# A change to a kernel

A Trainium2 kernel in raw Bass. Each change is traced through the code before it is run; then its result is given, and at the end why.

## The inputs

From the reference program:

~~~python
kernel_name = 'mk_dlrm_tower_d1_rec_r8_28bdd8'
~~~

The reference program's inputs, by name, type and shape:

~~~text
r_dense_t: float32 [512, 256]
ids: int32 [512, 26]
tbl_0: float32 [1250, 64]
tbl_1: float32 [12500, 64]
tbl_2: float32 [12500, 64]
tbl_3: float32 [1250, 64]
tbl_4: float32 [12500, 64]
tbl_5: float32 [1250, 64]
tbl_6: float32 [1250, 64]
tbl_7: float32 [1000, 64]
tbl_8: float32 [1250, 64]
tbl_9: float32 [1250, 64]
tbl_10: float32 [1000, 64]
tbl_11: float32 [1250, 64]
tbl_12: float32 [1250, 64]
tbl_13: float32 [1000, 64]
tbl_14: float32 [1000, 64]
tbl_15: float32 [125000, 64]
tbl_16: float32 [125000, 64]
tbl_17: float32 [1000, 64]
tbl_18: float32 [12500, 64]
tbl_19: float32 [1250, 64]
tbl_20: float32 [1250, 64]
tbl_21: float32 [1000, 64]
tbl_22: float32 [125000, 64]
tbl_23: float32 [12500, 64]
tbl_24: float32 [12500, 64]
tbl_25: float32 [1000, 64]
W_top1: float32 [768, 512]
b_top1: float32 [512]
W_top2: float32 [512, 256]
b_top2: float32 [256]
W_top3: float32 [256, 1]
L0_rec_Wd: float32 [128, 256]
L0_rec_gd: float32 [128]
L0_rec_bd: float32 [128]
L0_rec_Ws: float32 [128, 64]
L0_rec_gs: float32 [128]
L0_rec_bs: float32 [128]
L0_rec_Wsi: float32 [32, 26]
L0_rec_gsi: float32 [32]
L0_rec_bsi: float32 [32]
L0_rec_Wl: float32 [512, 528]
L0_rec_gl: float32 [512]
L0_rec_bl: float32 [512]
~~~

## The kernel

This version passes the check below. Parts that the changes do not touch are left out, as marked.

~~~python
from contextlib import ExitStack
import numpy as np
import concourse.bass as bass
from concourse import mybir
ALU = mybir.AluOpType
ACT = mybir.ActivationFunctionType
AX_X = mybir.AxisListType.X
F32 = mybir.dt.float32
BF16 = mybir.dt.bfloat16
I32 = mybir.dt.int32
P = 128
EPS = 1e-5
B = 512
NF = 26
D = 64
E = 128
PR = 32
DENSE = 256
OUT = 512
KEPT = 384
H1 = 512
H2 = 256
GROUP = 128
NG = B // GROUP
TILES = GROUP * NF // P
PAIRS = TILES // 2
HALF = TILES // 2
QS = 16
QUARTERS = GROUP // QS
BLOCKS = QUARTERS // 2
QUAD = 4 * D
ITEMS = 2 * PR + 3
SLOTS = QS // 4
NB = GROUP // 4
KC = PR // 8
ROW_ONE, ROW_S, ROW_XS = 32, 64, 96
ROWS_X = ROW_XS + 1
def span(k):
    return P * k // NF, (P * k + P - 1) // NF
SPANS = [span(k)[1] - span(k)[0] + 1 for k in range(HALF)]
AT = [sum(SPANS[:k]) for k in range(HALF)]
NSPAN = sum(SPANS)
def pieces(k):
    lo, hi = span(k)
    out = []
    for c in range(BLOCKS):
        a, b = max(lo, QS * c), min(hi, QS * c + QS - 1)
        if a <= b:
            out.append((c, (a - QS * c) * PR, (b - a + 1) * PR, (AT[k] + a - lo) * PR))
    return out
LAST_PAIR = [(QS * NF * (c + 1) - 1) // P for c in range(BLOCKS)]
FIRST_PAIR = [QS * NF * c // P for c in range(BLOCKS)]
STEPS = NG * PAIRS
QUADS = STEPS // 2
QUADS_AHEAD = 3
TICKS = 4
END = 190
def pairs_at(tick, lag, n=STEPS):
    k, rest = divmod(tick - lag, TICKS)
    return [k] if rest == 0 and 0 <= k < n else []
def quads_at(tick, lag):
    return [k // 2 for k in pairs_at(tick, lag) if k % 2 == 0]
def blocks_at(tick, lag):
    return [BLOCKS * (k // PAIRS) + c for k in pairs_at(tick, lag) for c in range(BLOCKS) if LAST_PAIR[c] == k % PAIRS]
def groups_at(tick, lag, n=NG):
    return [g for g in range(n) if TICKS * PAIRS * (g + 1) + lag == tick]
def gram_entry(p, k):
    i, c = p % PR, KC * (p // PR) + k
    return None if i == c else (i, c) if i > c else (PR - 1 - i, PR - 1 - c)
STACKING = 16 * 4 * 4
ACT_PARTS = [(1, 1), (1, 2), (1, 3), (3, 2), (3, 3)]
POOL_PARTS = [(2, 0), (2, 1), (2, 2), (2, 3)]
DVE_PARTS = [(a, r) for a in range(4) for r in range(4) if (a, r) not in ACT_PARTS + POOL_PARTS]
EARLY = NB // 2
NTU, NPC = 2, 2
def wait_if_any(eng, semaphore, value):
    if value > 0:
        eng.wait_ge(semaphore, value)
def dlrm_tower(nc, t):
    ctx = ExitStack()
    with ctx:
        def sb(name, shape, dt=F32):
            return ctx.enter_context(nc.sbuf_tensor(name, shape, dt))
        def pb(name, shape):
            return ctx.enter_context(nc.psum_tensor(name, shape, F32))
        def sem(name):
            return ctx.enter_context(nc.semaphore(name))
# ... lines 88 to 102 left out
        T = sb("T", [P, GROUP // 2, ITEMS])
# ... lines 104 to 107 left out
        f_bn = sb("f_bn", [P, 6])
        f_mv = sb("f_mv", [P, 2])
        f_sd = sb("f_sd", [P, 1])
        f_r = sb("f_r", [P, 1])
        znorm = sb("znorm", [P, KEPT])
        zT = sb("zT", [P, KEPT // P, GROUP])
        h1 = sb("h1", [P, H1 // P, GROUP])
        h2 = sb("h2", [P, H2 // P, GROUP])
        y_row = sb("y_row", [1, B])
        wbd = sb("wbd", [P, NSPAN, PR])
        proj_w = sb("proj_w", [P, P + E])
        ident = proj_w[:, 0:P]
        wsT = proj_w[:, P:]
# ... lines 121 to 140 left out
        denseT = sb("denseT", [P, DENSE // P, B])
# ... lines 142 to 148 left out
        wl = sb("wl", [P, KC, OUT])
# ... lines 150 to 152 left out
        gg = sb("gg", [P, 4, KC])
# ... lines 154 to 160 left out
        w1 = sb("w1", [P, (KEPT + DENSE) // P, H1])
        b1 = sb("b1", [P, H1 // P])
# ... lines 163 to 168 left out
        TU = [pb(f"tu{i}", [P, 512]) for i in range(NTU)]
        PC = [pb(f"pc{i}", [P, QS, PR]) for i in range(NPC)]
        PY = [pb(f"py{i}", [P, QS, PR]) for i in range(2)]
        PZ = pb("pz", [P, 512])
        PZv = PZ[:, 0:SLOTS * ITEMS].rearrange("p (b c) -> p c b", c=ITEMS)
        PF = pb("pf", [P, 512])
        l_ids = sem("l_ids")
        l_proj = sem("l_proj")
# ... lines 177 to 179 left out
        l_late = sem("l_late")
# ... lines 181 to 192 left out
        m1_done = sem("m1_done")
        m2_done = sem("m2_done")
        m3_done = sem("m3_done")
        x_done = sem("x_done")
        sc_done = sem("sc_done")
        sc_ready = sem("sc_ready")
        xs_done = sem("xs_done")
        xt_done = sem("xt_done")
        w5_done = sem("w5_done")
        embT_ready = sem("embT_ready")
        wc_ready = sem("wc_ready")
        mbd_ready = sem("mbd_ready")
        u_sd_ready = sem("u_sd_ready")
        cs_ready = sem("cs_ready")
        ysq_ready = sem("ysq_ready")
        y_sd_ready = sem("y_sd_ready")
# ... lines 209 to 212 left out
        h1_ready = sem("h1_ready")
        h2_ready = sem("h2_ready")
        y_ready = sem("y_ready")
        x_ms_ready = sem("x_ms_ready")
        xT_ready = sem("xT_ready")
        x_sd_ready = sem("x_sd_ready")
        xs_ready = sem("xs_ready")
        zx_xs_ready = sem("zx_xs_ready")
        wl5_ready = sem("wl5_ready")
        dve_setup = sem("dve_setup")
        wsT_ready = sem("wsT_ready")
        wbd_ready = sem("wbd_ready")
        wsi_ready = sem("wsi_ready")
        wd_ready = sem("wd_ready")
        bias_ready = sem("bias_ready")
        x_r_ready = sem("x_r_ready")
        x_rows_ready = sem("x_rows_ready")
        wl_ready = sem("wl_ready")
        fold_ready = sem("fold_ready")
# ... lines 232 to 238 left out
        y_r_ready = sem("y_r_ready")
        T_ready = sem("T_ready")
        f_bn_ready = sem("f_bn_ready")
        f_mv_ready = sem("f_mv_ready")
        f_r_ready = sem("f_r_ready")
        znorm_ready = sem("znorm_ready")
        stacked = [sem(f"stacked{i}") for i in range(2)]
        late_stacked = sem("late_stacked")
        linear_ready = sem("linear_ready")
        turned = sem("turned")
        merged = sem("merged")
        stored = sem("stored")
        def f_bank(g):
            return PF if g < NG - 1 else PY[0][:, :, :].rearrange("p b c -> p (b c)")
        def folded(g, a, r, columns):
            at = PR * (a % 2) + KC * r
            of = gram[PR * a:PR * a + PR, g % 2, at:at + KC, columns]
            row, k, column = of.ap
            return bass.AP(of.tensor, of.offset, [row, (NB * (PR - KC - 2 * KC * r), 2), k, column])
        def layer1(g, m):
            return PF[:, P * m:P * m + P] if g < NG - 1 else [*TU, *(c[:, :, :].rearrange("p b c -> p (b c)") for c in PC)][m][:, 0:P]
        def layer2(g, m):
            return PF[:, P * m:P * m + P] if g < NG - 1 else [PF, PZ][m][:, 0:P]
        def layer3(g):
            return PF[0:1, 0:GROUP] if g < NG - 1 else TU[0][0:1, 0:GROUP]
        block = ctx.enter_context(nc.Block())
        @block.sync
        def _(sp):
            sp.dma_start(index_parts[:, :], t["index_parts"]).then_inc(l_ids, 16)
            sp.dma_start(proj_w[:, :], t["proj_w"]).then_inc(l_proj, 16)
            sp.dma_start(bias9[:, 0:E], t["bs"].partition_broadcast(P)).then_inc(l_nine, 16)
            sp.dma_start(sel9[:, :, :], t["sel9"]).then_inc(l_nine, 16)
            sp.wait_ge(gathered[0], 32)
            for dst, src in ((wl, "wl"), (wlx, "wlx"), (gb, "gb"), (sel, "sel"), (gbsi, "gbsi"), (mask, "mask"),
                             (glbl, "glbl"), (w1, "w1"), (b1, "b1"), (w2, "w2"), (b2, "b2"), (w3, "w3")):
                sp.dma_start(dst[tuple(slice(None) for _ in dst.shape)], t[src]).then_inc(l_late, 16)
            def stack(g, samples):
                sp.wait_ge(gram_ready, g * QUARTERS + samples.stop // SLOTS)
                wait_if_any(sp, f_done, g - 1)
                for a in range(4):
                    for r in range(4):
                        sp.dma_start(z[g % 2][PR * r:PR * r + PR, :, a, :, samples], folded(g, a, r, samples)).then_inc(stacked[g % 2], 16)
# ... lines 281 to 286 left out
        def _(pool):
# ... lines 288 to 291 left out
            def gather(pairs):
                for pair in pairs:
                    g, j = divmod(pair, PAIRS)
                    if pair % 2 == 0:
                        wait_if_any(pool, t_done, pair // 2 + 1 - QUADS_AHEAD)
                    for half in range(2):
                        pool.indirect_dma_start(
                            emb[:, 2 * pair + half, :], None, t["tables"],
                            bass.IndirectOffsetOnAxis(ap=rows_at[:, 2 * g + half, j:j + 1], axis=0),
                        ).then_inc(gathered[pair], 16)
            pool.tensor_tensor(rows_at[:, :, :], ids.rearrange("p (h k) -> p h k", k=HALF),
                               bases.unsqueeze(1).to_broadcast([P, NG * TILES // HALF, HALF]),
                               ALU.add).then_inc(rows_ready, 1)
            pool.wait_ge(rows_ready, 1)
            gather(range(6))
# ... lines 307 to 326 left out
        def _(pe):
            def transposes(i):
                for half in range(2):
                    pe.wait_ge(gathered[2 * i + half], 32)
                    if half == 0:
                        wait_if_any(pe, multiplied, i + 1 - NTU)
                    mm = pe.transpose(TU[i % NTU][:, P * half:P * half + P],
                                      emb[:, 4 * i + 2 * half:4 * i + 2 * half + 2, :].rearrange("p t d -> p (t d)"), ident)
                mm.then_inc(t_done, 1)
            def spread_products(i):
                pe.wait_ge(embT_ready, i + 1)
                for half in range(2):
                    mm = pe.matmul(TU[i % NTU][:, QUAD + P * half:QUAD + P * half + P],
                                   embT[:, i % 2, P * half:P * half + P], mbd[:, :], start=True, stop=True)
                mm.then_inc(v_done, 1)
            def combine(step):
                g, j = divmod(step, PAIRS)
                pe.wait_ge(scaled, (g * PAIRS + j) // 2 + 1)
                if g == 0:
                    pe.wait_ge(wbd_ready, j + 1)
                of = emb[:, 2 * (g * PAIRS + j):2 * (g * PAIRS + j) + 2, :].rearrange("p t d -> p (t d)")
                for c, col, n, at in pieces(j):
                    m = BLOCKS * g + c
                    first = j == FIRST_PAIR[c]
                    if first:
                        wait_if_any(pe, cs_ready, m + 1 - NPC)
                    mm = pe.matmul(PC[m % NPC][:, :, :].rearrange("p b c -> p (b c)")[:, col:col + n], of,
                                   wbd[:, :, :].rearrange("p b c -> p (b c)")[:, at:at + n],
                                   start=first, stop=col + n == QS * PR, skip_group_check=True)
                    if j == LAST_PAIR[c]:
                        mm.then_inc(c_done, 1)
            def project(m):
                pe.wait_ge(cs_ready, m + 1)
                wait_if_any(pe, T_ready, 2 * m)
                if m == 0:
                    pe.wait_ge(bias_ready, 1)
                    pe.wait_ge(wg_ready, 1)
                for half in range(2):
                    at = slice(D * half, D * half + D)
                    pe.matmul(PY[half][:, :, :].rearrange("p b c -> p (b c)"), bias_l[at, :],
                              bias_r[at, :, :].rearrange("p b c -> p (b c)"),
                              start=True, stop=False, skip_group_check=True)
                for half in range(2):
                    at = slice(D * half, D * half + D)
                    mm = pe.matmul(PY[half][:, :, :].rearrange("p b c -> p (b c)"), wg[at, :],
                                   cs[at, m % 2, :, :].rearrange("p b c -> p (b c)"),
                                   start=False, stop=True, skip_group_check=True)
                mm.then_inc(y_done, 1)
            def gram_products(m, half):
                pe.wait_ge(T_ready, 2 * m + half + 1)
                if m % BLOCKS == 0 and half == 0:
                    pe.wait_ge(xcol_ready, m // BLOCKS + 1)
                wait_if_any(pe, gram_ready, 2 * m + half)
                at = QS // 2 * (2 * (m % BLOCKS) + half)
                for b in range(SLOTS):
                    for h in range(2):
                        of = T[:, at + 2 * b + h, :]
                        mm = pe.matmul(PZ[2 * PR * h:2 * PR * h + 2 * PR, ITEMS * b:ITEMS * (b + 1)],
                                       of[:, 0:2 * PR], of, start=True, stop=True)
                mm.then_inc(z_done, 1)
            def flat_layer(g, k):
                if k == 0:
                    pe.wait_ge(merged, g + 1)
                    pe.wait_ge(zx_xs_ready, g + 1)
                    if g < NG - 1:
                        wait_if_any(pe, y_ready, g)
                    if g == 0:
                        pe.wait_ge(wl5_ready, 1)
                        pe.wait_ge(wl_ready, KC)
                if k < KC:
                    pe.matmul(f_bank(g)[:, :], zm[g % 2][:, k, :, :].rearrange("p a b -> p (a b)"), wl[:, k, :],
                              start=(k == 0), stop=False)
                else:
                    pe.wait_ge(linear_ready, g + 1)
                    pe.matmul(f_bank(g)[:, :], zx[g % 2][0:ROWS_X, :, :].rearrange("p a b -> p (a b)"), wl5[0:ROWS_X, :],
                              start=False, stop=True).then_inc(f_done, 1)
            def z_transposes(g):
                pe.wait_ge(znorm_ready, g + 1)
                for c in range(KEPT // P):
                    mm = pe.transpose(f_bank(g)[:, P * c:P * c + P], znorm[:, P * c:P * c + P], ident)
                mm.then_inc(tz_done, 1)
            def mlp1(g, m):
                pe.wait_ge(zT_ready, g + 1)
                for c in (3, 4, 0, 1, 2):
                    rhs = zT[:, c, :] if c < 3 else denseT[:, c - 3, GROUP * g:GROUP * (g + 1)]
                    mm = pe.matmul(layer1(g, m), w1[:, c, P * m:P * m + P], rhs, start=(c == 3), stop=(c == 2))
                mm.then_inc(m1_done, 1)
            def mlp1_dense(g, m):
                for c in (3, 4):
                    pe.matmul(layer1(g, m), w1[:, c, P * m:P * m + P], denseT[:, c - 3, GROUP * g:GROUP * (g + 1)],
                              start=(c == 3), stop=False)
            def mlp1_rest(g, m):
                pe.wait_ge(zT_ready, g + 1)
                for c in range(3):
                    mm = pe.matmul(layer1(g, m), w1[:, c, P * m:P * m + P], zT[:, c, :], start=False, stop=(c == 2))
                mm.then_inc(m1_done, 1)
            def mlp2(g):
                if g < NG - 1:
                    pe.wait_ge(h1_ready, (g + 1) * (H1 // P))
                    for m in range(H2 // P):
                        for c in range(H1 // P):
                            mm = pe.matmul(layer2(g, m), w2[:, c, P * m:P * m + P], h1[:, c, :],
                                           start=(c == 0), stop=(c == H1 // P - 1))
                else:
                    pe.wait_ge(y_ready, g)
                    for c in range(H1 // P):
                        pe.wait_ge(h1_ready, g * (H1 // P) + c + 1)
                        for m in range(H2 // P):
                            mm = pe.matmul(layer2(g, m), w2[:, c, P * m:P * m + P], h1[:, c, :],
                                           start=(c == 0), stop=(c == H1 // P - 1))
                mm.then_inc(m2_done, 1)
            def mlp3(g):
                pe.wait_ge(h2_ready, g + 1)
                for c in range(H2 // P):
                    mm = pe.matmul(layer3(g), w3[:, c:c + 1], h2[:, c, :],
                                   start=(c == 0), stop=(c == H2 // P - 1))
                mm.then_inc(m3_done, 1)
            def bias_sums():
                pe.wait_ge(consts_ready, 2)
                pe.wait_ge(wsi_ready, 1)
                pe.matmul(PZ[:, 0:PR], ones[0:NF, :], wsi_rows[0:NF, 0, :], start=True, stop=True).then_inc(sc_done, 1)
            def spread_matrix():
                pe.wait_ge(l_proj, 16)
                pe.wait_ge(wsT_ready, 1)
                pe.transpose(TU[1][:, 0:P], wsT, ident).then_inc(wc_done, 1)
                pe.wait_ge(wc_ready, 1)
                pe.matmul(TU[1][:, P:2 * P], wc[:, :], wc[:, :], start=True, stop=True).then_inc(m_done, 1)
            def x_projected():
                pe.wait_ge(wd_ready, 1)
                pe.wait_ge(l_dense, 32)
                for g in range(NG):
                    for c in range(DENSE // P):
                        mm = pe.matmul(PF[:, E * g:E * g + E], denseT[:, c, GROUP * g:GROUP * (g + 1)], wdT[:, c, :],
                                       start=(c == 0), stop=(c == DENSE // P - 1))
                mm.then_inc(x_done, 1)
            def x_transposes():
                pe.wait_ge(x_rows_ready, 1)
                for g in range(NG):
                    mm = pe.transpose(PF[:, GROUP * g:GROUP * (g + 1)], x_rows[:, g, :], ident)
                mm.then_inc(xt_done, 1)
            def x_sums():
                pe.wait_ge(xT_ready, 1)
                pe.matmul(PF[0:1, :], ones[:, 0:1], xT[:, :], start=True, stop=True).then_inc(xs_done, 1)
            def folded_weights():
                pe.wait_ge(fold_ready, 1)
                pe.wait_ge(xs_ready, 1)
                for k in range(KC):
                    pe.matmul(PF[0:ROWS_X, :], fold[:, k, :], wl[:, k, :], start=(k == 0), stop=False)
                pe.matmul(PF[0:ROWS_X, :], foldx[:, :], wlx[:, :], start=False, stop=True).then_inc(w5_done, 1)
            bias_sums()
            x_projected()
            spread_matrix()
            x_transposes()
            transposes(0)
            spread_products(0)
            transposes(1)
            for tick in range(END):
                for g in groups_at(tick, 59, NG - 2):
                    mlp1(g, 1)
                for m in blocks_at(tick, 16):
                    gram_products(m, 0)
                for g in groups_at(tick, 41, NG - 2):
                    flat_layer(g, 1)
                for g in groups_at(tick, 34, NG - 2):
                    flat_layer(g, 0)
                for g in groups_at(tick, 75, NG - 2):
                    mlp2(g)
                for i in quads_at(tick, -8):
                    spread_products(i)
                if tick == 4:
                    x_sums()
                for m in blocks_at(tick, 4):
                    project(m)
                for step in pairs_at(tick, 1):
                    combine(step)
                for m in blocks_at(tick, 19):
                    gram_products(m, 1)
                for g in groups_at(tick, 68, NG - 2):
                    mlp1(g, 3)
                for g in groups_at(tick, 41, NG - 2):
                    flat_layer(g, 2)
                for g in groups_at(tick, 46, NG - 2):
                    flat_layer(g, 3)
                for g in groups_at(tick, 53, NG - 2):
                    z_transposes(g)
                if tick == 19:
                    folded_weights()
                for g in groups_at(tick, 66, NG - 2):
                    mlp1(g, 2)
                for g in groups_at(tick, 47, NG - 2):
                    flat_layer(g, 4)
                for i in quads_at(tick, -13):
                    transposes(i)
                for g in groups_at(tick, 80, NG - 2):
                    mlp3(g)
                for g in groups_at(tick, 58, NG - 2):
                    mlp1(g, 0)
            last = NG - 1
            end = BLOCKS * NG - 1
            flat_layer(last - 1, 0)
            combine(STEPS - 4)
            spread_products(QUADS - 1)
# ... lines 529 to 562 left out
        def _(act):
            act.dma_start(comb_w[:, :], t["comb_w"]).then_inc(l_comb, 16)
            act.dma_start(wdT[:, :, :], t["wdT"]).then_inc(l_dense, 16)
            act.dma_start(denseT[:, :, :], t["denseT"]).then_inc(l_dense, 16)
            def spread_matrix():
                act.wait_ge(wc_done, 1)
                act.activation(wc[:, :], TU[1][:, 0:P], ACT.Copy, scale=float(E) ** -0.5).then_inc(wc_ready, 1)
                act.wait_ge(m_done, 1)
                act.wait_ge(consts_ready, 3)
                act.activation(mbd[0:D, 0:D], TU[1][0:D, P:P + D], ACT.Copy)
                act.activation(mbd[D:P, D:P], TU[1][D:P, P + D:2 * P], ACT.Copy).then_inc(mbd_ready, 1)
            def embT_copy(i):
                act.wait_ge(t_done, i + 1)
                act.activation(embT[:, i % 2, :], TU[i % NTU][:, 0:QUAD], ACT.Copy).then_inc(embT_ready, 1)
            def u_spread(i):
                act.wait_ge(u_ms_ready, i + 1)
                act.activation(u_sd[:, i % 2, :], u_ms[:, i % 2, :], ACT.Sqrt).then_inc(u_sd_ready, 1)
            def c_copy(m):
                act.wait_ge(c_done, m + 1)
                wait_if_any(act, y_done, m - 1)
                act.activation(cs[:, m % 2, :, :], PC[m % NPC][:, :, :], ACT.Copy).then_inc(cs_ready, 1)
            def y_square(m):
                act.wait_ge(y_done, m + 1)
                for half in range(2):
                    act.activation(ysq[:, half, :, :], PY[half][:, :, :], ACT.Square,
                                   scale=float(PR) ** -0.5).then_inc(ysq_ready, 1)
            def y_spread(m):
                act.wait_ge(y_ms_ready, 2 * m + 2)
                act.activation(y_sd[:, m % 2, :, :], y_ms[:, m % 2, :, :], ACT.Sqrt, bias=eps[:, :]).then_inc(y_sd_ready, 1)
            def gram_copy(m, half):
                g, q = m // BLOCKS, 2 * (m % BLOCKS) + half
                act.wait_ge(z_done, 2 * m + half + 1)
                wait_if_any(act, stacked[g % 2], STACKING * (g // 2))
                act.activation(gram[:, g % 2, :, SLOTS * q:SLOTS * (q + 1)], PZv,
                               ACT.Copy).then_inc(gram_ready, 1)
            def x_columns(g):
                wait_if_any(act, z_done, g * QUARTERS)
                act.activation(T[:, :, 2 * PR:2 * PR + 2].rearrange("p (b h) s -> p b h s", h=2),
                               xT[:, GROUP * g:GROUP * (g + 1)].rearrange("p (h s b) -> p b h s", h=2, s=2), ACT.Copy).then_inc(xcol_ready, 1)
            def x_sums_copy(g):
                act.wait_ge(consts_ready, 10)
                act.wait_ge(xs_ready, 1)
                wait_if_any(act, f_done, g - 1)
                act.activation(zx[g % 2][ROW_XS:ROW_XS + 1, :, :].rearrange("p a b -> p (a b)"),
                               xs[ROW_XS:ROW_XS + 1, g, :, :].rearrange("p a b -> p (a b)"),
                               ACT.Copy).then_inc(zx_xs_ready, 1)
            def f_spread(g):
                act.wait_ge(f_mv_ready, g + 1)
                act.activation(f_sd[:, :], f_mv[:, 1:2], ACT.Sqrt, bias=eps[:, :]).then_inc(f_sd_ready, 1)
            def z_scaled(g):
                act.wait_ge(l_late, 16 * 12)
                act.wait_ge(tz_done, g + 1)
                for c in range(KEPT // P):
                    a = act.activation(zT[:, c, :], f_bank(g)[:, P * c:P * c + P], ACT.Identity, scale=glbl[:, 0, c:c + 1], bias=glbl[:, 1, c:c + 1])
                a.then_inc(zT_ready, 1)
            def h1_relu(g):
                if g < NG - 1:
                    act.wait_ge(m1_done, (g + 1) * (H1 // P))
                for m in range(H1 // P):
                    if g == NG - 1:
                        act.wait_ge(m1_done, g * (H1 // P) + m + 1)
                    act.activation(h1[:, m, :], layer1(g, m), ACT.Relu, bias=b1[:, m:m + 1]).then_inc(h1_ready, 1)
            def h2_relu(g):
                act.wait_ge(m2_done, g + 1)
                for m in range(H2 // P):
                    a = act.activation(h2[:, m, :], layer2(g, m), ACT.Relu, bias=b2[:, m:m + 1])
                a.then_inc(h2_ready, 1)
            def y_copy(g):
                act.wait_ge(m3_done, g + 1)
                act.activation(y_row[0:1, GROUP * g:GROUP * (g + 1)], layer3(g),
                               ACT.Copy).then_inc(y_ready, 1)
            def xs_copy():
                act.wait_ge(xs_done, 1)
                act.activation(xs[ROW_XS:ROW_XS + 1, :, :, :].rearrange("p g a b -> p (g a b)"), PF[0:1, :],
                               ACT.Copy).then_inc(xs_ready, 1)
            def wl5_copy():
                act.wait_ge(w5_done, 1)
                act.activation(wl5[0:ROWS_X, :], PF[0:ROWS_X, :], ACT.Copy).then_inc(wl5_ready, 1)
            def late_stack(g, samples):
                act.wait_ge(gram_ready, QUARTERS * (g + 1))
                for a, r in ACT_PARTS:
                    i = act.activation(z[g % 2][PR * r:PR * r + PR, :, a, :, samples], folded(g, a, r, samples), ACT.Copy)
                i.then_inc(late_stacked, 1)
            def x_spread():
                act.wait_ge(x_done, 1)
                for g in range(NG):
                    a = act.activation(xsq[:, g, :], PF[:, E * g:E * g + E], ACT.Square, scale=float(E) ** -0.5,
                                       accum_out=x_ms[:, g:g + 1])
                a.then_inc(x_ms_ready, 1)
                act.wait_ge(x_ms_ready, 1)
                act.activation(x_sd[:, :], x_ms[:, :], ACT.Sqrt, bias=eps[:, :]).then_inc(x_sd_ready, 1)
            def x_scaled():
                act.wait_ge(xt_done, 1)
                act.activation(xT[:, :], PF[:, :], ACT.Identity, scale=gdbd[:, 0:1],
                               bias=gdbd[:, 1:2]).then_inc(xT_ready, 1)
            act.wait_ge(consts_ready, 2)
            act.activation(warm[:, :], eps[:, :], ACT.Sqrt)
            spread_matrix()
            x_spread()
            x_scaled()
            embT_copy(0)
            u_spread(0)
            embT_copy(1)
            for tick in range(END):
                for m in blocks_at(tick, 5):
                    y_square(m)
                for g in groups_at(tick, 49, NG - 2):
                    f_spread(g)
                for g in groups_at(tick, -48, NG - 1):
                    x_sums_copy(g)
# ... lines 673 to 678 left out
                for m in blocks_at(tick, 0):
                    c_copy(m)
                for g in groups_at(tick, -30):
                    x_columns(g)
                if tick == 38:
                    wl5_copy()
                if tick == 1:
                    xs_copy()
                for i in quads_at(tick, -12):
                    embT_copy(i)
                for i in quads_at(tick, -6):
                    u_spread(i)
                for m in blocks_at(tick, 7):
# ... lines 692 to 726 left out
        def _(dve):
            steps = [0]
            def chain(ins):
                steps[0] += 1
                ins.then_inc(dve_setup, 1)
                dve.wait_ge(dve_setup, steps[0])
            def bias_parts():
                dve.wait_ge(l_nine, 32)
                dve.wait_ge(l_comb, 16)
                dve.wait_ge(sc_done, 1)
                chain(dve.tensor_copy(bias9[:, E:], PZ[:, 0:PR]))
                chain(dve.tensor_copy(part[:, 0, :], bias9[:, :]))
                chain(dve.tensor_tensor(rest[:, 0, :], bias9[:, :], part[:, 0, :], ALU.subtract))
                chain(dve.tensor_copy(part[:, 1, :], rest[:, 0, :]))
                chain(dve.tensor_tensor(rest[:, 1, :], rest[:, 0, :], part[:, 1, :], ALU.subtract))
                chain(dve.tensor_copy(part[:, 2, :], rest[:, 1, :]))
                chain(dve.tensor_tensor(chosen[:, :, :], part[:, :, :], sel9[:, :, :], ALU.mult))
                chain(dve.tensor_reduce(acc9[:, :], chosen[:, :, :].rearrange("p i w -> p w i"), AX_X, ALU.add))
                chain(dve.tensor_copy(bias_l[:, :], acc9[:, 0:E]))
                dve.tensor_copy(bias_r[:, :, :], acc9[:, E:].unsqueeze(1).to_broadcast([P, QS, PR])).then_inc(bias_ready, 1)
            def place(k):
                if k == 0:
                    dve.wait_ge(wsi_ready, 1)
                n = SPANS[k]
                dve.tensor_tensor(wbd[:, AT[k]:AT[k] + n, :], wsi_rows[:, k, :].unsqueeze(1).to_broadcast([P, n, PR]),
                                  in_span[:, AT[k]:AT[k] + n].unsqueeze(2).to_broadcast([P, n, PR]),
                                  ALU.mult).then_inc(wbd_ready, 1)
            def x_normalised():
                dve.wait_ge(x_sd_ready, 1)
                dve.reciprocal(x_r[:, :], x_sd[:, :]).then_inc(x_r_ready, 1)
                dve.wait_ge(x_r_ready, 1)
                dve.tensor_tensor(x_rows[:, :, :], PF[:, :].rearrange("p (g e) -> p g e", e=E),
                                  x_r[:, :].unsqueeze(2).to_broadcast([P, NG, E]), ALU.mult).then_inc(x_rows_ready, 1)
            def fold_weights():
                dve.wait_ge(l_late, 16 * 12)
                dve.wait_ge(consts_ready, 10)
                ga, gB, ba, bB = (gb[:, i, :] for i in range(4))
# ... lines 764 to 770 left out
                chain(dve.tensor_tensor(to, sel[:, 0, :, :], gg[:, 1, :].unsqueeze(2).to_broadcast([P, KC, PR]), ALU.mult))
                chain(dve.tensor_tensor(to, to, fold_b[:, :, :], ALU.add))
                chain(dve.tensor_scalar(fold[:, :, ROW_ONE:ROW_ONE + 1], gg[:, 3, :].unsqueeze(2), float(E), None,
                                        ALU.mult))
                chain(dve.tensor_scalar(foldx[:, 0:PR], ident[0:PR, 0:PR], gbsi[:, 0:1], None, ALU.mult))
                dve.tensor_copy(foldx[:, ROW_XS:ROW_XS + 1], gbsi[:, 1:2]).then_inc(fold_ready, 1)
            def scale_wl(k):
                dve.wait_ge(w5_done, 1)
                dve.tensor_scalar(wl[:, k, :], wl[:, k, :], gg[:, 0, k:k + 1], None, ALU.mult).then_inc(wl_ready, 1)
            def centre_ws():
                dve.wait_ge(l_proj, 16)
                chain(dve.tensor_reduce(ws_m[:, :], wsT, AX_X, ALU.add))
                chain(dve.tensor_scalar(ws_m[:, :], ws_m[:, :], -1.0 / E, None, ALU.mult))
                dve.tensor_tensor(wsT, wsT, ws_m[:, :].to_broadcast([P, E]), ALU.add).then_inc(wsT_ready, 1)
            def centre_wsi():
                dve.wait_ge(l_comb, 16)
                chain(dve.tensor_reduce(wsi_m[:, :], wsi_rows, AX_X, ALU.add))
                chain(dve.tensor_scalar(wsi_m[:, :], wsi_m[:, :], -1.0 / PR, None, ALU.mult))
                dve.tensor_tensor(wsi_rows, wsi_rows, wsi_m[:, :].unsqueeze(2).to_broadcast([P, HALF, PR]),
                                  ALU.add).then_inc(wsi_ready, 1)
            def centre_wd():
                dve.wait_ge(l_dense, 32)
                chain(dve.tensor_reduce(wd_m[:, :], wdT[:, :, :], AX_X, ALU.add))
                chain(dve.tensor_scalar(wd_m[:, :], wd_m[:, :], -1.0 / E, None, ALU.mult))
                dve.tensor_tensor(wdT[:, :, :], wdT[:, :, :], wd_m[:, :].unsqueeze(2).to_broadcast([P, DENSE // P, E]),
                                  ALU.add).then_inc(wd_ready, 1)
            def gamma_weights():
                dve.wait_ge(wsT_ready, 1)
                dve.tensor_tensor(wg[:, :], wsT, gs_b, ALU.mult).then_inc(wg_ready, 1)
            def u_sums(i):
                dve.wait_ge(v_done, i + 1)
                dve.tensor_tensor(prod[:, i % 2, :], TU[i % NTU][:, QUAD:2 * QUAD],
                                  emb[:, 4 * i:4 * i + 4, :].rearrange("p t d -> p (t d)"), ALU.mult).then_inc(multiplied, 1)
                dve.wait_ge(multiplied, i + 1)
                dve.tensor_reduce(u_sum[:, i % 2, :], prod[:, i % 2, :].rearrange("p (t d) -> p t d", d=D), AX_X,
                                  ALU.add).then_inc(u_sum_ready, 1)
                dve.wait_ge(u_sum_ready, i + 1)
                dve.tensor_scalar(u_ms[:, i % 2, :], u_sum[:, i % 2, :], 0.0, EPS, ALU.max, ALU.add).then_inc(u_ms_ready, 1)
            def scale_rows(i):
                dve.wait_ge(u_sd_ready, i + 1)
                dve.reciprocal(u_r[:, i % 2, :], u_sd[:, i % 2, :]).then_inc(u_r_ready, 1)
                dve.wait_ge(u_r_ready, i + 1)
                rows = emb[:, 4 * i:4 * i + 4, :]
                dve.tensor_tensor(rows, rows, u_r[:, i % 2, :].unsqueeze(2).to_broadcast([P, 4, D]),
                                  ALU.mult).then_inc(scaled, 1)
            def y_sums(m):
                for half in range(2):
                    dve.wait_ge(ysq_ready, 2 * m + half + 1)
                    dve.tensor_reduce(y_ms[:, m % 2, half, :], ysq[:, half, :, :], AX_X, ALU.add).then_inc(y_ms_ready, 1)
            def normalise(m):
                dve.wait_ge(y_sd_ready, m + 1)
                dve.reciprocal(y_r[:, m % 2, :, :], y_sd[:, m % 2, :, :]).then_inc(y_r_ready, 1)
                dve.wait_ge(y_r_ready, m + 1)
                at = QS * (m % BLOCKS)
                for half in range(2):
                    to = T[:, at + QS // 2 * half:at + QS // 2 * (half + 1), 0:2 * PR].rearrange("p b (s c) -> p b s c", s=2)
                    dve.tensor_tensor(to, PY[half][:, :, :].rearrange("p (b s) c -> p b s c", s=2),
                                      y_r[:, m % 2, half, :].rearrange("p (b s) -> p b s", s=2).unsqueeze(3)
                                      .to_broadcast([P, QS // 2, 2, PR]), ALU.mult).then_inc(T_ready, 1)
            def merge(g):
                if g < NG - 1:
                    dve.wait_ge(stacked[g % 2], STACKING * (g // 2 + 1))
                else:
                    dve.wait_ge(late_stacked, 3)
                dve.stream_shuffle(zm[g % 2][:, ::-1, :, :].rearrange("p k a b -> p a k b"), z[g % 2][:, 1, :, :, :],
                                   [PR - 1 - i for i in range(PR)]).then_inc(turned, 1)
                dve.wait_ge(turned, g + 1)
                dve.copy_predicated(zm[g % 2][:, :, :, :], mask[:, :].unsqueeze(2).unsqueeze(3).to_broadcast([P, KC, 4, NB]),
                                    z[g % 2][:, 0, :, :, :].rearrange("p a k b -> p k a b")).then_inc(merged, 1)
            def late_stack(g, samples):
                dve.wait_ge(gram_ready, QUARTERS * (g + 1))
                for a, r in DVE_PARTS:
                    i = dve.tensor_copy(z[g % 2][PR * r:PR * r + PR, :, a, :, samples], folded(g, a, r, samples))
                i.then_inc(late_stacked, 1)
            def z_stats(g):
                dve.wait_ge(f_done, g + 1)
                dve.bn_stats(f_bn[:, :], f_bank(g)[:, :]).then_inc(f_bn_ready, 1)
                dve.wait_ge(f_bn_ready, g + 1)
                dve.bn_aggr(f_mv[:, :], f_bn[:, :]).then_inc(f_mv_ready, 1)
            def z_normalised(g):
                dve.wait_ge(f_sd_ready, g + 1)
                dve.reciprocal(f_r[:, :], f_sd[:, :]).then_inc(f_r_ready, 1)
                dve.wait_ge(f_r_ready, g + 1)
                dve.tensor_scalar(znorm[:, :], f_bank(g)[:, 0:KEPT], f_mv[:, 0:1], f_r[:, :],
                                  ALU.subtract, ALU.mult).then_inc(znorm_ready, 1)
            def linear_features(g, a):
                if a == 0:
                    dve.wait_ge(gram_ready, (g + 1) * QUARTERS)
                    wait_if_any(dve, f_done, g - 1)
                of = gram[PR * a:PR * a + PR, g % 2, :, :]
                dve.tensor_copy(zx[g % 2][0:PR, a, :], of[:, 2 * PR + a % 2, :])
                i = dve.tensor_copy(zx[g % 2][ROW_S:ROW_S + PR, a, :], of[:, ITEMS - 1, :])
                if a == 3:
                    i.then_inc(linear_ready, 1)
            centre_wsi()
            centre_wd()
            centre_ws()
            bias_parts()
            gamma_weights()
            place(0)
            x_normalised()
            u_sums(0)
            place(1)
            scale_rows(0)
            place(2)
            u_sums(1)
            for tick in range(END):
                for g in groups_at(tick, 27, NG - 1):
                    merge(g)
                if tick == 9:
                    fold_weights()
                for g in groups_at(tick, 49, NG - 2):
                    z_normalised(g)
# ... lines 884 to 891 left out
                for g in groups_at(tick, 22, NG - 1):
                    linear_features(g, 1)
                for i in quads_at(tick, -9):
                    u_sums(i)
                for i in quads_at(tick, -5):
                    scale_rows(i)
                for k in pairs_at(tick, 64, KC):
                    scale_wl(k)
                for k in pairs_at(tick, -11, HALF):
                    place(k)
                for m in blocks_at(tick, 6):
                    y_sums(m)
                for g in groups_at(tick, 21, NG - 1):
                    linear_features(g, 0)
            last = NG - 1
# ... lines 907 to 912 left out
            z_stats(last - 1)
            z_normalised(last - 1)
            y_sums(end)
            normalise(end)
            late_stack(last, slice(EARLY, NB))
            merge(last)
            for k in range(4):
                linear_features(last, k)
            z_stats(last)
            z_normalised(last)
def layouts(inputs):
    f32 = np.float32
    a = {k: np.asarray(v) for k, v in inputs.items()}
# ... lines 926 to 929 left out
    half, c, b, s = np.meshgrid(np.arange(2), np.arange(BLOCKS), np.arange(SLOTS), np.arange(4), indexing="ij")
# ... lines 931 to 940 left out
    out["comb_w"] = np.concatenate([wsi_rows.reshape(P, HALF * PR), in_span, np.tile(a["L0_rec_gs"], (P, 1)),
# ... lines 942 to 950 left out
    wl = np.zeros((P, KC, OUT), f32)
# ... lines 952 to 967 left out
    w1 = np.concatenate([a["W_top1"][:KEPT], a["W_top1"][OUT:]], axis=0)
# ... lines 969 to 974 left out
def kernel(**inputs):
    import concourse.bacc as bacc
    from concourse.bass_utils import run_bass_kernel_spmd
    nc = bacc.Bacc("TRN2", target_bir_lowering=False, num_devices=1)
    arrays = {f"{k}_dram": v for k, v in layouts(inputs).items()}
    t = {k[:-5]: nc.dram_tensor(k, v.shape, mybir.dt.from_np(v.dtype), kind="ExternalInput").ap()
         for k, v in arrays.items()}
    t["out"] = nc.dram_tensor("y_dram", (B, 1), F32, kind="ExternalOutput").ap()
    dlrm_tower(nc, t)
    r = run_bass_kernel_spmd(nc, [arrays], core_ids=[0])
    return r.results[0]["y_dram"]
~~~

## The check

Each version is built for the chip and then run in the instruction-level simulator with its race detector on. The run must end, and the outputs must be finite and agree with the reference within bounds. A version can fail by a data race, a semaphore race, a deadlock, NaN or inf, wrong values, a read of memory that it has not written, or a refusal by the build. The simulator fills memory that was never written with NaN and refuses most reads of bytes that still belong to an earlier tile.

## Change 1, to the kernel above

~~~diff
--- before.py
+++ after.py
@@ -54,7 +54,7 @@
 QUADS = STEPS // 2
 QUADS_AHEAD = 3
 TICKS = 4
-END = 190
+START, END = -24, 190
 def pairs_at(tick, lag, n=STEPS):
     k, rest = divmod(tick - lag, TICKS)
     return [k] if rest == 0 and 0 <= k < n else []
@@ -111,6 +111,7 @@
         f_r = sb("f_r", [P, 1])
         znorm = sb("znorm", [P, KEPT])
         zT = sb("zT", [P, KEPT // P, GROUP])
+        dense1 = sb("dense1", [P, H1 // P, (NG - 1) * GROUP])
         h1 = sb("h1", [P, H1 // P, GROUP])
         h2 = sb("h2", [P, H2 // P, GROUP])
         y_row = sb("y_row", [1, B])
@@ -199,6 +200,7 @@
         xs_done = sem("xs_done")
         xt_done = sem("xt_done")
         w5_done = sem("w5_done")
+        d1_done = sem("d1_done")
         embT_ready = sem("embT_ready")
         wc_ready = sem("wc_ready")
         mbd_ready = sem("mbd_ready")
@@ -219,6 +221,7 @@
         xs_ready = sem("xs_ready")
         zx_xs_ready = sem("zx_xs_ready")
         wl5_ready = sem("wl5_ready")
+        d1_ready = sem("d1_ready")
         dve_setup = sem("dve_setup")
         wsT_ready = sem("wsT_ready")
         wbd_ready = sem("wbd_ready")
@@ -242,6 +245,7 @@
         f_mv_ready = sem("f_mv_ready")
         f_r_ready = sem("f_r_ready")
         znorm_ready = sem("znorm_ready")
+        h1_sum_ready = sem("h1_sum_ready")
         stacked = [sem(f"stacked{i}") for i in range(2)]
         late_stacked = sem("late_stacked")
         linear_ready = sem("linear_ready")
@@ -330,11 +334,17 @@
                     pe.wait_ge(gathered[2 * i + half], 32)
                     if half == 0:
                         wait_if_any(pe, multiplied, i + 1 - NTU)
+                    if half == 0 and i == 0:
+                        pe.wait_ge(l_proj, 16)
+                    if half == 0 and i == 1:
+                        pe.wait_ge(mbd_ready, 1)
                     mm = pe.transpose(TU[i % NTU][:, P * half:P * half + P],
                                       emb[:, 4 * i + 2 * half:4 * i + 2 * half + 2, :].rearrange("p t d -> p (t d)"), ident)
                 mm.then_inc(t_done, 1)
             def spread_products(i):
                 pe.wait_ge(embT_ready, i + 1)
+                if i == 0:
+                    pe.wait_ge(mbd_ready, 1)
                 for half in range(2):
                     mm = pe.matmul(TU[i % NTU][:, QUAD + P * half:QUAD + P * half + P],
                                    embT[:, i % 2, P * half:P * half + P], mbd[:, :], start=True, stop=True)
@@ -391,6 +401,7 @@
                     if g < NG - 1:
                         wait_if_any(pe, y_ready, g)
                     if g == 0:
+                        pe.wait_ge(d1_ready, H1 // P)
                         pe.wait_ge(wl5_ready, 1)
                         pe.wait_ge(wl_ready, KC)
                 if k < KC:
@@ -405,12 +416,21 @@
                 for c in range(KEPT // P):
                     mm = pe.transpose(f_bank(g)[:, P * c:P * c + P], znorm[:, P * c:P * c + P], ident)
                 mm.then_inc(tz_done, 1)
+            def dense_layer(m):
+                if m == 0:
+                    pe.wait_ge(l_late, 16 * 12)
+                    pe.wait_ge(wl5_ready, 1)
+                wait_if_any(pe, d1_ready, m)
+                for c in range(DENSE // P):
+                    mm = pe.matmul(PF[:, 0:(NG - 1) * GROUP], w1[:, 3 + c, P * m:P * m + P], denseT[:, c, 0:(NG - 1) * GROUP],
+                                   start=(c == 0), stop=(c == DENSE // P - 1))
+                mm.then_inc(d1_done, 1)
             def mlp1(g, m):
                 pe.wait_ge(zT_ready, g + 1)
-                for c in (3, 4, 0, 1, 2):
-                    rhs = zT[:, c, :] if c < 3 else denseT[:, c - 3, GROUP * g:GROUP * (g + 1)]
-                    mm = pe.matmul(layer1(g, m), w1[:, c, P * m:P * m + P], rhs, start=(c == 3), stop=(c == 2))
-                mm.then_inc(m1_done, 1)
+                for c in range(3):
+                    mm = pe.matmul(layer1(g, m), w1[:, c, P * m:P * m + P], zT[:, c, :], start=(c == 0), stop=(c == 2))
+                if m == H1 // P - 1:
+                    mm.then_inc(m1_done, 1)
             def mlp1_dense(g, m):
                 for c in (3, 4):
                     pe.matmul(layer1(g, m), w1[:, c, P * m:P * m + P], denseT[:, c - 3, GROUP * g:GROUP * (g + 1)],
@@ -422,7 +442,7 @@
                 mm.then_inc(m1_done, 1)
             def mlp2(g):
                 if g < NG - 1:
-                    pe.wait_ge(h1_ready, (g + 1) * (H1 // P))
+                    pe.wait_ge(h1_ready, g + 1)
                     for m in range(H2 // P):
                         for c in range(H1 // P):
                             mm = pe.matmul(layer2(g, m), w2[:, c, P * m:P * m + P], h1[:, c, :],
@@ -430,7 +450,7 @@
                 else:
                     pe.wait_ge(y_ready, g)
                     for c in range(H1 // P):
-                        pe.wait_ge(h1_ready, g * (H1 // P) + c + 1)
+                        pe.wait_ge(h1_ready, g + c + 1)
                         for m in range(H2 // P):
                             mm = pe.matmul(layer2(g, m), w2[:, c, P * m:P * m + P], h1[:, c, :],
                                            start=(c == 0), stop=(c == H1 // P - 1))
@@ -473,14 +493,17 @@
                 for k in range(KC):
                     pe.matmul(PF[0:ROWS_X, :], fold[:, k, :], wl[:, k, :], start=(k == 0), stop=False)
                 pe.matmul(PF[0:ROWS_X, :], foldx[:, :], wlx[:, :], start=False, stop=True).then_inc(w5_done, 1)
-            bias_sums()
-            x_projected()
-            spread_matrix()
-            x_transposes()
-            transposes(0)
-            spread_products(0)
-            transposes(1)
-            for tick in range(END):
+            for tick in range(START, END):
+                if tick == -22:
+                    bias_sums()
+                if tick == -21:
+                    spread_matrix()
+                if tick == -3:
+                    x_projected()
+                if tick == 0:
+                    x_transposes()
+                for m in pairs_at(tick, 44, H1 // P):
+                    dense_layer(m)
                 for g in groups_at(tick, 59, NG - 2):
                     mlp1(g, 1)
                 for m in blocks_at(tick, 16):
@@ -501,7 +524,7 @@
                     combine(step)
                 for m in blocks_at(tick, 19):
                     gram_products(m, 1)
-                for g in groups_at(tick, 68, NG - 2):
+                for g in groups_at(tick, 63, NG - 2):
                     mlp1(g, 3)
                 for g in groups_at(tick, 41, NG - 2):
                     flat_layer(g, 2)
@@ -511,7 +534,7 @@
                     z_transposes(g)
                 if tick == 19:
                     folded_weights()
-                for g in groups_at(tick, 66, NG - 2):
+                for g in groups_at(tick, 61, NG - 2):
                     mlp1(g, 2)
                 for g in groups_at(tick, 47, NG - 2):
                     flat_layer(g, 4)
@@ -519,7 +542,7 @@
                     transposes(i)
                 for g in groups_at(tick, 80, NG - 2):
                     mlp3(g)
-                for g in groups_at(tick, 58, NG - 2):
+                for g in groups_at(tick, 57, NG - 2):
                     mlp1(g, 0)
             last = NG - 1
             end = BLOCKS * NG - 1
@@ -615,13 +638,23 @@
                 for c in range(KEPT // P):
                     a = act.activation(zT[:, c, :], f_bank(g)[:, P * c:P * c + P], ACT.Identity, scale=glbl[:, 0, c:c + 1], bias=glbl[:, 1, c:c + 1])
                 a.then_inc(zT_ready, 1)
+            def dense_copy(m):
+                if m == 0:
+                    act.wait_ge(l_late, 16 * 12)
+                act.wait_ge(d1_done, m + 1)
+                act.activation(dense1[:, m, :], PF[:, 0:(NG - 1) * GROUP], ACT.Identity, bias=b1[:, m:m + 1]).then_inc(d1_ready, 1)
             def h1_relu(g):
                 if g < NG - 1:
-                    act.wait_ge(m1_done, (g + 1) * (H1 // P))
-                for m in range(H1 // P):
-                    if g == NG - 1:
-                        act.wait_ge(m1_done, g * (H1 // P) + m + 1)
-                    act.activation(h1[:, m, :], layer1(g, m), ACT.Relu, bias=b1[:, m:m + 1]).then_inc(h1_ready, 1)
+                    act.wait_ge(h1_sum_ready, g + 1)
+                    act.activation(h1[:, :, :], h1[:, :, :], ACT.Relu).then_inc(h1_ready, 1)
+                else:
+                    for m in range(H1 // P):
+                        act.wait_ge(m1_done, g + m + 1)
+                        act.activation(h1[:, m, :], layer1(g, m), ACT.Relu, bias=b1[:, m:m + 1]).then_inc(h1_ready, 1)
+            def scale_wl(k):
+                act.wait_ge(w5_done, 1)
+                act.wait_ge(fold_ready, 1)
+                act.activation(wl[:, k, :], wl[:, k, :], ACT.Copy, scale=gg[:, 0, k:k + 1]).then_inc(wl_ready, 1)
             def h2_relu(g):
                 act.wait_ge(m2_done, g + 1)
                 for m in range(H2 // P):
@@ -657,13 +690,17 @@
                                bias=gdbd[:, 1:2]).then_inc(xT_ready, 1)
             act.wait_ge(consts_ready, 2)
             act.activation(warm[:, :], eps[:, :], ACT.Sqrt)
-            spread_matrix()
-            x_spread()
-            x_scaled()
-            embT_copy(0)
-            u_spread(0)
-            embT_copy(1)
-            for tick in range(END):
+            for tick in range(START, END):
+                if tick == -21:
+                    spread_matrix()
+                if tick == -2:
+                    x_spread()
+                if tick == 1:
+                    x_scaled()
+                for m in pairs_at(tick, 44, H1 // P):
+                    dense_copy(m)
+                for k in pairs_at(tick, 64, KC):
+                    scale_wl(k)
                 for m in blocks_at(tick, 5):
                     y_square(m)
                 for g in groups_at(tick, 49, NG - 2):
@@ -682,7 +719,7 @@
                     x_columns(g)
                 if tick == 38:
                     wl5_copy()
-                if tick == 1:
+                if tick == 5:
                     xs_copy()
                 for i in quads_at(tick, -12):
                     embT_copy(i)
@@ -774,9 +811,12 @@
                                         ALU.mult))
                 chain(dve.tensor_scalar(foldx[:, 0:PR], ident[0:PR, 0:PR], gbsi[:, 0:1], None, ALU.mult))
                 dve.tensor_copy(foldx[:, ROW_XS:ROW_XS + 1], gbsi[:, 1:2]).then_inc(fold_ready, 1)
-            def scale_wl(k):
-                dve.wait_ge(w5_done, 1)
-                dve.tensor_scalar(wl[:, k, :], wl[:, k, :], gg[:, 0, k:k + 1], None, ALU.mult).then_inc(wl_ready, 1)
+            def first_layer_sums(g):
+                dve.wait_ge(m1_done, g + 1)
+                dve.wait_ge(d1_ready, H1 // P)
+                wait_if_any(dve, m2_done, g)
+                dve.tensor_tensor(h1[:, :, :], PF[:, :].rearrange("p (m b) -> p m b", b=GROUP),
+                                  dense1[:, :, GROUP * g:GROUP * (g + 1)], ALU.add).then_inc(h1_sum_ready, 1)
             def centre_ws():
                 dve.wait_ge(l_proj, 16)
                 chain(dve.tensor_reduce(ws_m[:, :], wsT, AX_X, ALU.add))
@@ -862,19 +902,21 @@
                 i = dve.tensor_copy(zx[g % 2][ROW_S:ROW_S + PR, a, :], of[:, ITEMS - 1, :])
                 if a == 3:
                     i.then_inc(linear_ready, 1)
-            centre_wsi()
-            centre_wd()
-            centre_ws()
-            bias_parts()
-            gamma_weights()
-            place(0)
-            x_normalised()
-            u_sums(0)
-            place(1)
-            scale_rows(0)
-            place(2)
-            u_sums(1)
-            for tick in range(END):
+            for tick in range(START, END):
+                if tick == -23:
+                    centre_ws()
+                if tick == -22:
+                    centre_wsi()
+                if tick == -15:
+                    bias_parts()
+                if tick == -14:
+                    gamma_weights()
+                if tick == -13:
+                    centre_wd()
+                if tick == -1:
+                    x_normalised()
+                for g in groups_at(tick, 69, NG - 2):
+                    first_layer_sums(g)
                 for g in groups_at(tick, 27, NG - 1):
                     merge(g)
                 if tick == 9:
@@ -895,9 +937,7 @@
                     u_sums(i)
                 for i in quads_at(tick, -5):
                     scale_rows(i)
-                for k in pairs_at(tick, 64, KC):
-                    scale_wl(k)
-                for k in pairs_at(tick, -11, HALF):
+                for k in pairs_at(tick, -12, HALF):
                     place(k)
                 for m in blocks_at(tick, 6):
                     y_sums(m)
@@ -916,6 +956,7 @@
             normalise(end)
             late_stack(last, slice(EARLY, NB))
             merge(last)
+            first_layer_sums(last - 1)
             for k in range(4):
                 linear_features(last, k)
             z_stats(last)
~~~

### Trace

1. The diff in order.
 - `START, END = -24, 190`: the PE, ACT and DVE tick loops begin at -24.
 - `dense1`: SBUF, 4 × 384 fp32, 6144 bytes per partition. New semaphores are `d1_done`, `d1_ready` and `h1_sum_ready`.
 - `transposes` gains waits on `l_proj` (i=0) and `mbd_ready` (i=1); `spread_products(0)` gains `mbd_ready`.
 - `flat_layer(0,0)` gains `d1_ready >= 4`.
 - `dense_layer(m)` is a new PE step into `PF[:, 0:384]`.
 - `mlp1` drops its dense part and increments `m1_done` only at m=3.
 - `mlp2` thresholds on `h1_ready` are renumbered.
 - The PE prelude moves to ticks -22, -21, -3 and 0; `mlp1` lags become 57, 59, 61, 63.
 - ACT gains `dense_copy` and `scale_wl`, and `h1_relu` is rewritten. Its prelude moves into the loop, and `xs_copy` moves from tick 1 to tick 5.
 - DVE loses `scale_wl` and gains `first_layer_sums`. Its prelude moves into the loop, and `place` has lag -12.

2. Constants: TILES = 128·26/128 = 26, PAIRS = 13, TICKS = 4, so a group spans 52 ticks. KC = 4, NG = 4. Growth of `dense1` is 6 KiB per partition; the total cannot be formed because many allocations are left out.

3. Do the removed prelude calls still run exactly once? `quads_at(tick, -13)` gives `transposes(0)` at -13, `(1)` at -5 and `(2)` at 3. `spread_products` has lag -8: quads 0, 1, 2 at -8, 0, 8. `embT_copy` (lag -12) runs at -12, -4, 4; `u_spread` at -6, 2; `u_sums` at -9, -1; `scale_rows` at -5, 3. `place(0..12)` runs at -12 to 36. Each index appears once.

4. Do the start-up writes to TU[1] remain ordered? `spread_matrix` uses TU[1], with ACT copying it to `wc` and then to `mbd`. `transposes(1)` overwrites TU[1]; its `pe.wait_ge(mbd_ready, 1)` comes after both ACT reads. `spread_products(0)` reads `mbd` after the same wait. `ident` is read at tick -13 after `l_proj >= 16`. Closed by these waits.

5. Does the early part deadlock? DVE: `centre_ws` (-23), `centre_wsi` (-22), `bias_parts` (-15, needs `sc_done` from `bias_sums` at -22, which needs `wsi_ready`), then `centre_wd` (-13). At -9 `u_sums(0)` waits on `v_done`, which PE issues at -8 after `embT_ready` (ACT -12) and `mbd_ready`. PE at -3 waits on `wd_ready`, already issued. ACT `x_spread` at -2 needs `x_done`, DVE `x_normalised` at -1 needs `x_sd_ready`, PE `x_transposes` at 0 needs `x_rows_ready`, and ACT `x_scaled` at 1 needs `xt_done`. Each step waits only on steps placed earlier, apart from `u_sums(0)` on DVE, which waits on a PE step that does not need a later DVE step. Every one of these is reachable.

6. The `PF` chain continues with `x_sums` on PE at tick 4: it waits for `xT_ready` and increments `xs_done`. ACT's reader is `xs_copy`, now `if tick == 5:`. It waits `xs_done >= 1` and its activation does `.then_inc(xs_ready, 1)`.
 Does anything on ACT need `xs_ready` before tick 5? The ACT loop has `for g in groups_at(tick, -48, NG - 1): x_sums_copy(g)`. `groups_at` fires when `TICKS * PAIRS * (g + 1) + lag == tick`. For g=0 that is 52 - 48 = 4; for g=1, 56; for g=2, 108. So `x_sums_copy(0)` is issued at tick 4.

7. `x_sums_copy(0)` contains `act.wait_ge(consts_ready, 10)` and `act.wait_ge(xs_ready, 1)`. The printed code increments `xs_ready` in `xs_copy` alone, on ACT. ACT's stream runs in order, so the wait at tick 4 sits in front of the instruction at tick 5 that would satisfy it. In the passing version `xs_copy` ran at tick 1, ahead of tick 4. The new start of the loop adds no earlier call: negative ticks never equal 5. The wait cannot be met, whatever the timing.

8. What follows from it? ACT stops at tick 4. `c_copy`, `embT_copy` and the rest after it never issue; `folded_weights` on PE waits `xs_ready` and stops too. The output is never produced.

9. Could another failure appear before that stop? The bank `PF` goes through `x_projected`, ACT squares, the DVE multiply after `x_sd_ready`, then transposes after `x_rows_ready`. ACT and DVE reads of PF are separated by `x_sd_ready`, and PE rewrites only after `x_rows_ready`. `x_sums` rewrites `PF[0:1]` after `xT_ready`, when ACT has finished reading. PZ: `bias_parts` reads it after `sc_done`, and the gram products come behind `bias_ready` through `project`. No race appears in this range.

10. Remaining places, briefly. `dense_layer(m)` at 44, 48, 52, 56 waits `wl5_ready` and then `d1_ready >= m`, so PF is free each time. `dense_copy` adds `b1` with the Identity form, legal on ACT from PSUM. `flat_layer(0,0)` at tick 86 waits for all four copies. Output width is 384, within the 512 fp32 columns that the Trainium skill's page on PSUM gives for one bank.

11. `scale_wl` on ACT waits `w5_done` and `fold_ready`, so `wl` is not scaled under `folded_weights` and `gg` should be ready, though part of `fold_weights` is left out. It increments `wl_ready` four times, matching `KC`.

12. `mlp1` for groups 0 to 2 raises `m1_done` to 3; the last group uses g+m+1 = 4..7 in `h1_relu`, if `mlp1_rest` does the increments as its definition says. `h1_ready` is 3 after three groups, and `mlp2(3)` waits 4..7. `first_layer_sums(g)` overwrites `h1` only after `m2_done >= g`; `mlp2(g)` rewrites PF only after `h1_ready >= g+1`, past the DVE read. The counts agree.

13. `first_layer_sums(last - 1)` follows `merge(last)` on DVE. Whether ACT issues `h1_relu(2)` ahead of its `late_stack(3)`, which would be a second cycle, lies in omitted ACT lines and is left open.

14. Weighing: the tick 4 wait against the tick 5 increment on the one ACT stream is certain on every schedule and is met early, before the dense layer matters. The possible tail cycle is later and unproven, and the SBUF total is an open but small risk. The forecast is a hang, with ACT waiting for its own later `xs_copy`.

Verdict before the run: it deadlocks (chance of passing: 3 in 100).

### Result

The version deadlocked.

~~~text
DeadlockException: Deadlock detected!
simulate(): machine quiescent with 29 timeline(s) still parked — deadlock:
  core 0 I-1526: parked on SemWait { wait: SyncWait { sync_type: semaphore, id: 196, ant_name: Some("xs_ready"), wait_mode: sem_ge_imm, wait_value: Some(1), wait_reg: None }, receive_overhead_ns: 8 }
  core 0 I-2015: parked on SemWait { wait: SyncWait { sync_type: semaphore, id: 163, ant_name: Some("v_done"), wait_mode: sem_ge_imm, wait_value: Some(3), wait_reg: None }, receive_overhead_ns: 7 }
[cut]
~~~

## Trying a fix

Steps 6 and 7 found this fault: I-1526, parked on `xs_ready` at 1, fits `x_sums_copy(0)`; I-2015, parked on `v_done` at 3, fits `u_sums(2)` behind it. The rest is cut. The repair must place every `x_sums_copy` after `xs_copy`; lag -46 gives ticks 6, 58, 110.

~~~diff
--- before.py
+++ after.py
@@ -706,5 +706,5 @@
                 for g in groups_at(tick, 49, NG - 2):
                     f_spread(g)
-                for g in groups_at(tick, -48, NG - 1):
+                for g in groups_at(tick, -46, NG - 1):
                     x_sums_copy(g)
                 for m in blocks_at(tick, 16):
~~~

With lag -46, `xs_copy` at tick 5 raises `xs_ready` before `x_sums_copy(0)` at tick 6, and the first reader, `flat_layer(0, 0)`, comes at tick 86. For group 2 the wait on `f_done` at tick 110 follows the fifth flat step of group 0 at tick 99. Counts and space are unchanged. The main risk is the tail, where `first_layer_sums(last - 1)` follows `merge(last)` and the left-out ACT order could hide a second cycle. Chance of passing: 82 in 100.

The patched version passed the check.

The run confirms the new order on ACT: `x_sums_copy(0)`, at tick 6, now follows `xs_copy()`. The patch cures the fault; the patched version was not run on a chip. It gives up two ticks of lead for `x_sums_copy` in groups 0 to 2. By the printed order, moving `xs_copy` to tick 3 would mend it as well; that was not run. "the first reader, `flat_layer(0, 0)`" is false: that step waits on `zx_xs_ready` but multiplies `zm`; `flat_layer(0, 4)` reads `zx` at tick 99.

## Why change 1 failed

The deciding rule is that one engine's instructions wait in program order, so a wait cannot be met by an increment behind it on the same stream. Before the change the place of `xs_copy` in the tick loop kept the increment ahead of the wait; `xs_ready` can hold the copy back but cannot reorder the stream. A chip would hang too: the Trainium skill's page on debugging hangs lists unsatisfiable semaphore waits as a cause. Not run there.

The trace in hindsight. The forecast of a deadlock was right. Steps 6 and 7 decided it.

Step 5 is false in "apart from `u_sums(0)` on DVE": `u_sums(1)` at tick -1 also waits on a later PE step, `spread_products(1)` at tick 0. It is harmless, since `x_normalised` stands before it on DVE.

Step 8 is false in "`folded_weights` on PE waits `xs_ready` and stops too": PE stops at tick 8, in `spread_products(2)` on `embT_ready` >= 3, and never reaches tick 19.

Step 13 rested on left-out ACT lines. The patched version leaves the tail as it was, so its pass settles that doubt and the SBUF total, for the simulator.

To carry over. When calls are moved between ticks of a per-engine schedule, check each wait that needs increments from its own engine: enough of them must still stand ahead of it in that engine's stream, the order inside one tick included. A wait that another engine's increments meet needs no earlier tick there, only that no cycle of waits is formed.
